# A change to a kernel

A Trainium2 kernel in Tile for eight cores. Each change is traced through the code before it is run; then its result is given, and at the end why.

## The inputs

From the reference program:

~~~python
kernel_name = 'mk_seq_preln_d1_jaxref_r8_37118f'
~~~

The reference program's inputs, by name, type and shape, before any split over the cores:

~~~text
L0_attn_x: bfloat16 [8, 512, 128]
L0_attn_w_q: bfloat16 [128, 1024]
L0_attn_w_kv: bfloat16 [128, 2048]
L0_attn_w_out: bfloat16 [1024, 128]
L0_attn_b_out: bfloat16 [128]
L0_attn_sort_w: bfloat16 [1, 12, 128, 64]
L0_ffn_attn_nw: bfloat16 [128]
L0_ffn_attn_nb: bfloat16 [128]
L0_ffn_wg: bfloat16 [128, 8]
L0_ffn_inter_w: bfloat16 [8, 128, 512]
L0_ffn_inter_b: bfloat16 [8, 512]
L0_ffn_output_w: bfloat16 [8, 512, 128]
L0_ffn_output_b: bfloat16 [8, 128]
L0_ffn_res_inter_w: bfloat16 [128, 512]
L0_ffn_res_inter_b: bfloat16 [512]
L0_ffn_res_output_w: bfloat16 [512, 128]
L0_ffn_res_output_b: bfloat16 [128]
L0_ffn_res_coef: bfloat16 [128, 2]
~~~

## The kernel

This version passes the check below.

~~~python
import numpy as np
import ml_dtypes
from concourse import bass, mybir
DT = mybir.dt
ACT = mybir.ActivationFunctionType
ALU = mybir.AluOpType
AX = mybir.AxisListType
ENG = mybir.EngineType
NEG = -30000.0
def input_shard_spec():
    return {"L0_attn_x": (("core_a", "core_b", "hbm"), None, None)}
def _consts():
    p = np.arange(128)
    ident = np.eye(128, dtype=np.float32)
    c = np.arange(64)
    u = (p % 32) // 8
    mask_s = np.where(((c[None, :] % 32) // 8) == u[:, None], 0.0, NEG)
    cb = c // 8
    d = cb[None, :] - u[:, None]
    mid = (d >= 0) & (d <= 2) & (c[None, :] < 48)
    first = mid & ~((p[:, None] < 32) & (c[None, :] < 8))
    last = mid & ~((p[:, None] >= 96) & (c[None, :] >= 40))
    ml = [np.where(m, 0.0, NEG) for m in (first, mid, last)]
    tri = (p[:, None] < p[None, :]).astype(np.float32)
    bf = ml_dtypes.bfloat16
    c1 = np.concatenate([ident.astype(bf).view(np.uint16), ident.astype(np.float16).view(np.uint16)], axis=1).view(bf)
    b16 = np.concatenate([-ident, mask_s] + ml + [tri, np.ones((128, 128))], axis=1).astype(bf)
    sel = np.zeros((128, 8, 128), np.float32)
    for e in range(8):
        sel[32 * (e % 4) + e, e, :] = 1.0
    bind = (p[:, None] // 8 == np.arange(16)[None, :]).astype(np.float32)
    rev = np.broadcast_to(8.0 - np.arange(8), (128, 8))
    f32 = np.concatenate([bind, rev, -np.ones((128, 128)), ident], axis=1)
    before = (np.arange(8)[None, :] < np.arange(8)[:, None]).astype(np.float32)
    return c1, b16, sel.reshape(128, 1024).astype(bf), f32.astype(np.float32), before.astype(np.float32)
def kernel(tc, ins, outs):
    nc = tc.nc
    F32, F16, BF = DT.float32, DT.float16, DT.bfloat16
    out = outs[0]
    c1_np, b16_np, sel_np, f32_np, before_np = _consts()
    c1_d = nc.inline_tensor(c1_np, name="c_c1")
    b16_d = nc.inline_tensor(b16_np, name="c_b16")
    sel_d = nc.inline_tensor(sel_np, name="c_sel")
    f32_d = nc.inline_tensor(f32_np, name="c_f32")
    bef_d = nc.inline_tensor(before_np, name="c_bef")
    pid = nc.sync.partition_id()
    with (
        tc.sbuf_pool(name="w", bufs=1) as W,
        tc.sbuf_pool(name="k", bufs=3) as K3,
        tc.psum_pool(name="ps", bufs=4) as PS,
        tc.psum_pool(name="pq", bufs=1) as PQ,
        tc.manual_schedule(engines={ENG.PE, ENG.Activation, ENG.DVE}),
    ):
        mm, act, V = nc.tensor.matmul, nc.scalar.activation, nc.vector
        def psum(shape=(128, 512), dtype=F32):
            return PS.tile(list(shape), dtype, tag="ps", name="ps")
        def quad():
            return PQ.tile([128, 4, 512], F32, tag="pq", name="pq")
        x_sb = W.tile([128, 4, 128], BF, name="x_sb")
        nc.sync.dma_start(x_sb[:], ins["L0_attn_x"][0].rearrange("(t p) d -> p t d", p=128))
        c1 = W.tile([128, 256], BF, name="c1")
        nc.scalar.dma_start(c1[:], c1_d[:, :])
        wq = W.tile([128, 1024], BF, name="wq")
        nc.sync.dma_start(wq[:], ins["L0_attn_w_q"][:, :])
        wk = W.tile([128, 1024], BF, name="wk")
        nc.scalar.dma_start(wk[:], ins["L0_attn_w_kv"][:, 0:1024])
        cf = W.tile([128, f32_np.shape[1]], F32, name="cf")
        nc.sync.dma_start(cf[:], f32_d[:, :])
        nc.scalar.preload_act_table_set("natural_log_exp_and_others")
        sw = W.tile([128, 2, 6, 64], BF, name="sw")
        sw_src = ins["L0_attn_sort_w"][0].rearrange("(q h) (s e) v -> h e s q v", h=2, s=2)
        for s in range(2):
            for h2 in range(2):
                nc.sync.dma_start(sw[h2 * 64:(h2 + 1) * 64, s], sw_src[h2, :, s])
        wv = W.tile([128, 1024], BF, name="wv")
        nc.sync.dma_start(wv[:], ins["L0_attn_w_kv"][:, 1024:2048])
        cb = W.tile([128, b16_np.shape[1]], BF, name="cb")
        nc.sync.dma_start(cb[:], b16_d[:, :])
        wo = W.tile([128, 8, 128], BF, name="wo")
        nc.sync.dma_start(wo[:], ins["L0_attn_w_out"].rearrange("(c p) d -> p c d", p=128))
        wgb = W.tile([128, 10], BF, name="wgb")
        nwb = W.tile([128, 2], BF, name="nwb")
        rbi = W.tile([128, 4], BF, name="rbi")
        bob = W.tile([128, 128], BF, name="bob")
        x32 = W.tile([128, 4, 128], F32, name="x32")
        epsb = W.tile([128, 2], F32, name="epsb")
        nc.gpsimd.memset(epsb[:, 0:1], 1e-5)
        nc.gpsimd.memset(epsb[:, 1:2], 1e-17)
        nc.gpsimd.tensor_copy(x32[:], x_sb[:])
        nc.gpsimd.dma_start(bob[:], ins["L0_attn_b_out"][:].partition_broadcast(128))
        nc.gpsimd.dma_start(wgb[:, 0:8], ins["L0_ffn_wg"][:, :])
        nc.gpsimd.dma_start(wgb[:, 8:10], ins["L0_ffn_res_coef"][:, :])
        nc.gpsimd.dma_start(nwb[:, 0:1], ins["L0_ffn_attn_nw"][:].unsqueeze(1))
        nc.gpsimd.dma_start(nwb[:, 1:2], ins["L0_ffn_attn_nb"][:].unsqueeze(1))
        nc.gpsimd.dma_start(rbi[:], ins["L0_ffn_res_inter_b"].rearrange("(c p) -> p c", p=128))
        bef = W.tile([1, 8], F32, name="bef")
        nc.sync.dma_start(bef[:], bef_d[bass.ds(pid, 1), :])
        wr1 = W.tile([128, 512], BF, name="wr1")
        nc.sync.dma_start(wr1[:], ins["L0_ffn_res_inter_w"][:, :])
        selt = W.tile([128, 8, 128], BF, name="selt")
        nc.sync.dma_start(selt[:], sel_d[:, :].rearrange("p (e m) -> p e m", e=8))
        w1 = W.tile([128, 8, 512], BF, name="w1")
        nc.sync.dma_start(w1[:], ins["L0_ffn_inter_w"].rearrange("e m i -> m e i"))
        b1 = W.tile([128, 512], BF, name="b1")
        b2 = W.tile([128, 128], BF, name="b2")
        w2 = W.tile([128, 4, 8, 128], BF, name="w2")
        w2_src = ins["L0_ffn_output_w"].rearrange("e (c p) d -> p c e d", p=128)
        for c in range(4):
            nc.sync.dma_start(w2[:, c], w2_src[:, c])
        wr2 = W.tile([128, 4, 128], BF, name="wr2")
        nc.sync.dma_start(wr2[:], ins["L0_ffn_res_output_w"].rearrange("(c p) d -> p c d", p=128))
        ident = c1[:, 0:128]
        i16 = c1[:, 128:256].bitcast(F16)
        negid = cb[:, 0:128]
        mask_s = cb[:, 128:192]
        mask_l = [cb[:, 192 + 64 * i:256 + 64 * i] for i in range(3)]
        tri = cb[:, 384:512]
        ones16 = cb[:, 512:640]
        bind = cf[:, 0:16]
        rev = cf[:, 16:24]
        neg1 = cf[:, 24:152]
        id32 = cf[:, 152:280]
        XA = W.tile([128, 13312], F16, name="XA")
        xnT = XA[:, 0:544]
        nc.gpsimd.memset(xnT[:, 0:8], 0.0)
        nc.gpsimd.memset(xnT[:, 520:544], 0.0)
        nc.gpsimd.memset(b1[:], 0.0)
        nc.gpsimd.memset(b2[:], 0.0)
        nc.sync.dma_start(b1[0:8], ins["L0_ffn_inter_b"][:, :])
        nc.sync.dma_start(b2[0:8], ins["L0_ffn_output_b"][:, :])
        nc.sync.dma_start(b2[8:9], ins["L0_ffn_res_output_b"][:].unsqueeze(0))
        fT = W.tile([128, 512], BF, name="fT")
        nc.gpsimd.memset(fT[:], 0.0)
        ohb = W.tile([128, 4, 128], BF, name="ohb")
        nc.gpsimd.memset(ohb[:], 0.0)
        nwf = W.tile([128, 2], F32, name="nwf")
        nc.gpsimd.tensor_copy(nwf[:], nwb[:])
        wg32 = W.tile([128, 10], F32, name="wg32")
        nc.gpsimd.tensor_copy(wg32[:], wgb[:])
        rbf = W.tile([128, 4], F32, name="rbf")
        nc.gpsimd.tensor_copy(rbf[:], rbi[:])
        xb32 = W.tile([128, 4, 128], F32, name="xb32")
        nc.gpsimd.tensor_tensor(xb32[:], x32[:], bob[:].unsqueeze(1).broadcast_to([128, 4, 128]), ALU.add)
        st = W.tile([128, 4, 6], F32, name="st")
        mv = W.tile([128, 4, 2], F32, name="mv")
        lnv = W.tile([128, 4], F32, name="lnv")
        rs = W.tile([128, 4], F32, name="rs")
        mr = W.tile([128, 4], F32, name="mr")
        brs = W.tile([128, 2, 4, 16], F32, name="brs")
        xn16 = W.tile([128, 4, 128], F16, name="xn16")
        for t in range(4):
            V.bn_stats(st[:, t], x_sb[:, t])
        for t in range(4):
            V.bn_aggr(mv[:, t], st[:, t])
        act(lnv[:], mv[:, :, 1], ACT.Ln, bias=epsb[:, 0:1])
        act(rs[:], lnv[:], ACT.Exp, scale=-0.5)
        for t in range(4):
            V.tensor_scalar(xn16[:, t], x_sb[:, t], mv[:, t, 0:1], rs[:, t:t + 1], ALU.subtract, ALU.mult)
        bind4 = bind.unsqueeze(1).broadcast_to([128, 4, 16])
        V.tensor_tensor(mr[:], mv[:, :, 0], rs[:], ALU.mult)
        V.tensor_tensor(brs[:, 0], bind4, rs[:].unsqueeze(2).broadcast_to([128, 4, 16]), ALU.mult)
        V.tensor_tensor(brs[:, 1], bind4, mr[:].unsqueeze(2).broadcast_to([128, 4, 16]), ALU.mult)
        wqT = W.tile([128, 8, 128], BF, name="wqT")
        wkT = W.tile([128, 8, 128], BF, name="wkT")
        ptq = psum((128, 8, 128), BF)
        for j in range(8):
            nc.tensor.transpose(ptq[:, j], wq[:, j * 128:(j + 1) * 128], ident)
        nc.scalar.copy(wqT[:], ptq[:])
        ptk = psum((128, 8, 128), BF)
        for j in range(8):
            nc.tensor.transpose(ptk[:, j], wk[:, j * 128:(j + 1) * 128], ident)
        V.tensor_copy(wkT[:], ptk[:])
        ptx = psum((128, 512), F16)
        for t in range(4):
            nc.tensor.transpose(ptx[:, t * 128:(t + 1) * 128], xn16[:, t], i16)
        V.tensor_copy(xnT[:, 8:520], ptx[:])
        xTp = W.tile([128, 8, 64], F16, name="xTp")
        nc.scalar.copy(xTp[:], ptx[:].rearrange("p (v t) -> p t v", t=8))
        xbT = W.tile([128, 64], F32, name="xbT")
        pxb = psum()
        for t in range(4):
            mm(pxb[:, t * 16:(t + 1) * 16], x32[:, t], brs[:, 0, t], start=(t == 0), stop=False, skip_group_check=True)
        mm(pxb[:, 0:64], neg1, brs[:, 1].rearrange("p t b -> p (t b)"), start=False, stop=True, skip_group_check=True)
        V.tensor_copy(xbT[:], pxb[:, 0:64])
        B32 = W.tile([128, 2, 6, 64], F32, name="B32")
        for h2 in range(2):
            pb = psum()
            rows = slice(h2 * 64, h2 * 64 + 64)
            for q in range(6):
                mm(pb[:, q * 64:(q + 1) * 64], wqT[rows, q + 2], sw[rows, 0, q], start=True, stop=False, skip_group_check=True)
                mm(pb[:, q * 64:(q + 1) * 64], wkT[rows, q + 2], sw[rows, 1, q], start=False, stop=True, skip_group_check=True)
            (V.tensor_copy if h2 else nc.scalar.copy)(B32[:, h2], pb[:, 0:384].rearrange("p (q v) -> p q v", q=6))
        A = W.tile([128, 16, 128], F16, name="A")
        Aq = A[:, :].rearrange("p (q h) d -> p q h d", h=2)
        def emit_A(g, ev):
            pa = psum()
            h2, lo = g % 2, (g // 2) * 4
            rows = slice(h2 * 64, h2 * 64 + 64)
            for j in range(4):
                mm(pa[:, j * 128:(j + 1) * 128], wqT[rows, lo + j], wkT[rows, lo + j], start=True, stop=True, skip_group_check=True)
            ev(Aq[:, lo:lo + 4, h2], pa[:].rearrange("p (j d) -> p j d", j=4))
        emit_A(0, nc.scalar.copy)
        emit_A(1, nc.scalar.copy)
        pr = psum()
        for h2 in range(2):
            mm(pr[h2 * 64:h2 * 64 + 64, 0:384], xbT[:], B32[:, h2].rearrange("p q v -> p (q v)"), start=True, stop=True)
        prv = pr[:, 0:384].rearrange("p (q v) -> p q v", q=6)
        rm = W.tile([128, 6], F32, name="rm")
        rx = W.tile([128, 6, 64], F32, name="rx")
        rr = W.tile([128, 6], F32, name="rr")
        R16 = W.tile([128, 6, 64], F16, name="R16")
        xnP = W.tile([128, 4, 128], F16, name="xnP")
        ptp = psum((128, 4, 128), F16)
        for m in range(4):
            nc.tensor.transpose(ptp[:, m], xTp[:, 2 * m:2 * m + 2].rearrange("p t v -> p (t v)"), i16)
        nc.scalar.copy(xnP[:], ptp[:])
        G = W.tile([128, 16, 512], F16, name="G")
        def emit_G(h, on_v):
            pg = psum()
            mm(pg[:], A[:, h], xnT[:, 8:520], start=True, stop=True)
            sc = 1.0 if h < 4 else 0.125
            if on_v:
                V.tensor_scalar(G[:, h], pg[:], sc, None, ALU.mult)
            else:
                act(G[:, h], pg[:], ACT.Copy, scale=sc)
        Xv = XA[:, 544:544 + 6144].rearrange("p (h u t) -> p t h u", h=12, t=8)
        def emit_Xr(half):
            for m in range(4):
                for t2 in range(2):
                    px = psum()
                    rows = slice(t2 * 64, t2 * 64 + 64)
                    mm(px[:, 0:384], xnP[rows, m], RT[rows, half * 3:half * 3 + 3].rearrange("p q u -> p (q u)"), start=True, stop=True)
                    dst = Xv[:, 2 * m + t2, half * 6:half * 6 + 6]
                    src = px[:, 0:384].rearrange("p (h u) -> p h u", h=6)
                    (V.tensor_copy if t2 else nc.scalar.copy)(dst, src)
        XT = W.tile([128, 4, 12, 128], F16, name="XT")
        def emit_XT(t):
            for k in range(2):
                pt = psum((128, 6, 128), F16)
                for j in range(6):
                    o = 544 + (6 * k + j) * 512 + t * 128
                    nc.tensor.transpose(pt[:, j], XA[:, o:o + 128], i16)
                V.tensor_copy(XT[:, t, 6 * k:6 * k + 6], pt[:])
        xs = W.tile([128, 2, 4, 128], F16, name="xs")
        def emit_xs():
            for s in range(2):
                pt = psum((128, 4, 128), F16)
                for t in range(4):
                    o = 32 * s + t * 128
                    nc.tensor.transpose(pt[:, t], xnT[:, o:o + 128], i16)
                V.tensor_copy(xs[:, s], pt[:])
        wvT = W.tile([128, 8, 128], BF, name="wvT")
        VO = W.tile([128, 16, 128], F16, name="VO")
        VOq = VO[:, :].rearrange("p (q h) d -> p q h d", h=2)
        def emit_wvT():
            pt = psum((128, 8, 128), BF)
            for j in range(8):
                nc.tensor.transpose(pt[:, j], wv[:, j * 128:(j + 1) * 128], ident)
            V.tensor_copy(wvT[:], pt[:])
        def emit_VO(g):
            pa = psum()
            h2, lo = g % 2, (g // 2) * 4
            rows = slice(h2 * 64, h2 * 64 + 64)
            for j in range(4):
                mm(pa[:, j * 128:(j + 1) * 128], wvT[rows, lo + j], wo[rows, lo + j], start=True, stop=True, skip_group_check=True)
            act(VOq[:, lo:lo + 4, h2], pa[:].rearrange("p (j d) -> p j d", j=4), ACT.Copy, scale=64.0)
        V.tensor_reduce(rm[:], prv, AX.X, ALU.max)
        V.tensor_scalar(rm[:], rm[:], 0.0, None, ALU.max)
        V.scalar_tensor_tensor(rx[:], prv, 0.0, rm[:].unsqueeze(2).broadcast_to([128, 6, 64]), ALU.max, ALU.subtract)
        act(rx[:], rx[:], ACT.Exp)
        emit_G(0, True)
        emit_G(1, False)
        emit_G(2, False)
        emit_A(2, nc.scalar.copy)
        emit_A(3, nc.scalar.copy)
        V.tensor_reduce(rr[:], rx[:], AX.X, ALU.add)
        V.reciprocal(rr[:], rr[:])
        V.tensor_tensor(R16[:], rx[:], rr[:].unsqueeze(2).broadcast_to([128, 6, 64]), ALU.mult)
        emit_G(3, False)
        RT = W.tile([128, 6, 128], F16, name="RT")
        ptr = psum((128, 6, 128), F16)
        for q in range(6):
            for t2 in range(2):
                nc.tensor.transpose(ptr[t2 * 64:t2 * 64 + 64, q], R16[:, q], i16)
        V.tensor_copy(RT[:], ptr[:])
        for h in range(4, 8):
            emit_G(h, h % 2 == 1)
        emit_Xr(0)
        x1 = W.tile([128, 4, 128], F32, name="x1")
        psv, Ps, PTs, mxs, o16s, oTs = {}, {}, {}, {}, {}, {}
        pov = {}
        GRP = ((0, 6), (6, 11), (11, 16))
        def emit_S(i):
            t, half = divmod(i, 2)
            ps = psum()
            pv = ps[:].rearrange("p (h j) -> p h j", h=8)
            psv[i] = pv
            if half == 0:
                ml = mask_l[0 if t == 0 else 2 if t == 3 else 1]
                mm(pv[:, 0:4], ident, ml.unsqueeze(1).broadcast_to([128, 4, 64]), start=True, stop=False, skip_group_check=True)
                mm(pv[:, 4:8], ident, mask_s.unsqueeze(1).broadcast_to([128, 4, 64]), start=False, stop=False, skip_group_check=True)
            else:
                mm(pv, ident, mask_s.unsqueeze(1).broadcast_to([128, 8, 64]), start=True, stop=False, skip_group_check=True)
            for hh in range(8):
                h = half * 8 + hh
                for b in range(4):
                    rows = slice(b * 32, b * 32 + 32)
                    tok = t * 128 + b * 32
                    gl = G[:, h, tok:tok + 32]
                    if h < 4:
                        mm(pv[rows, hh, 0:48], gl, xnT[:, tok:tok + 48], start=False, stop=False, skip_group_check=True)
                    else:
                        d = 536 + (h - 4) * 512
                        keys = XA[:, 8 + tok:8 + tok + 2 * d].rearrange("p (s c) -> p s c", s=2)[:, :, 0:32]
                        mm(pv[rows, hh].rearrange("p (s c) -> p s c", s=2), gl, keys, start=False, stop=False, skip_group_check=True)
        def emit_M(i):
            mxs[i] = K3.tile([128, 8], BF, name="mx")
            V.tensor_reduce(mxs[i][:], psv[i], AX.X, ALU.max)
        def emit_XE(i):
            mm(psv[i], negid, mxs[i][:].unsqueeze(2).broadcast_to([128, 8, 64]), start=False, stop=True, skip_group_check=True)
            Ps[i] = K3.tile([128, 8, 64], F16, name="P")
            act(Ps[i][:], psv[i], ACT.Exp)
        Pn = {}
        def emit_SUM(i):
            sm = K3.tile([128, 2, 8], F32, name="sm")
            V.tensor_reduce(sm[:, 0], Ps[i][:], AX.X, ALU.add)
            V.reciprocal(sm[:, 1], sm[:, 0])
            Pn[i] = K3.tile([128, 8, 64], F16, name="Pn")
            (V if i == 7 else nc.gpsimd).tensor_tensor(Pn[i][:], Ps[i][:], sm[:, 1].unsqueeze(2).broadcast_to([128, 8, 64]), ALU.mult)
        def emit_T(i):
            t, half = divmod(i, 2)
            if half == 0:
                PTs[t] = K3.tile([128, 16, 2, 32], F16, name="PT")
            V.transpose(PTs[t][:, half * 8:half * 8 + 8].rearrange("p h s q -> p (h s q)"), Pn[i][:].rearrange("p h j -> p (h j)"))
        def emit_AV(i):
            t, half = divmod(i, 2)
            PT = PTs[t]
            av = quad()
            avv = av[:, :, 0:256].rearrange("p b (h q) -> p b h q", q=32)
            B4 = [(b, slice(b * 32, b * 32 + 32)) for b in range(4)]
            if half == 0:
                for s in range(2):
                    for b, rows in B4:
                        mm(avv[:, b, 0:4], xs[rows, s, t], PT[rows, 0:4, s], start=(s == 0), stop=False, skip_group_check=True, tile_position=(b * 32, 0))
            lo = 4 if half == 0 else 0
            for b, rows in B4:
                mm(avv[:, b, lo:8], xn16[rows, t], PT[rows, half * 8 + lo:half * 8 + 8, 0], start=(half == 1), stop=False, skip_group_check=True, tile_position=(b * 32, 0))
            for hh in range(lo, 8):
                h = half * 8 + hh
                for b, rows in B4:
                    mm(avv[:, b, hh], XT[rows, t, h - 4], PT[rows, h, 1], start=False, stop=(hh == 7), skip_group_check=True, tile_position=(b * 32, 0))
            if half == 0:
                oTs[t] = K3.tile([128, 16, 4, 32], F16, name="oT")
            dst = oTs[t][:, half * 8:half * 8 + 8].rearrange("p h b q -> p b h q")
            if i == 7:
                nc.scalar.copy(dst[:, 0:2], avv[:, 0:2])
                V.tensor_copy(dst[:, 2:4], avv[:, 2:4])
            else:
                nc.scalar.copy(dst, avv)
        st2 = W.tile([128, 4, 6], F32, name="st2")
        mv2 = W.tile([128, 4, 2], F32, name="mv2")
        l2 = W.tile([128, 4, 2], F32, name="l2")
        rsz = W.tile([128, 4, 2], F32, name="rsz")
        z = W.tile([128, 4, 128], F32, name="z")
        a32 = W.tile([128, 512], F32, name="a32")
        a16 = W.tile([128, 512], BF, name="a16")
        base = W.tile([128, 4, 128], F32, name="base")
        bs = W.tile([128, 4, 2], F32, name="bs")
        lg = W.tile([128, 4, 10], F32, name="lg")
        def emit_W(t):
            pw = psum()
            for h in range(16):
                mm(pw[:, 0:128], oTs[t][:, h].rearrange("p b q -> p (b q)"), VO[:, h], start=(h == 0), stop=(h == 15))
            V.scalar_tensor_tensor(x1[:, t], pw[:, 0:128], 1.0 / 64.0, xb32[:, t], ALU.mult, ALU.add)
            V.bn_stats(st2[:, t], x1[:, t])
            V.bn_aggr(mv2[:, t], st2[:, t])
        def emit_L1(t):
            for k in range(2):
                act(l2[:, t, 1 - k:2 - k], mv2[:, t, 1:2], ACT.Ln, bias=epsb[:, 1 - k:2 - k])
            act(rsz[:, t], l2[:, t], ACT.Exp, scale=-0.5)
        def emit_Z(t, eng):
            eng.tensor_scalar(z[:, t], x1[:, t], mv2[:, t, 0:1], rsz[:, t, 1:2], ALU.subtract, ALU.mult)
        def emit_base(t):
            nc.gpsimd.tensor_scalar(bs[:, t, 0:1], rsz[:, t, 0:1], 1.0, None, ALU.add)
            nc.gpsimd.tensor_tensor(bs[:, t, 1:2], rsz[:, t, 0:1], mv2[:, t, 0:1], ALU.mult)
            nc.gpsimd.tensor_scalar(base[:, t], x1[:, t], bs[:, t, 0:1], bs[:, t, 1:2], ALU.mult, ALU.subtract)
        def emit_ZT(t):
            cols = slice(t * 128, t * 128 + 128)
            pz = psum()
            nc.tensor.transpose(pz[:, 0:128], z[:, t], id32)
            act(a32[:, cols], pz[:, 0:128], ACT.Identity, scale=nwf[:, 0:1], bias=nwf[:, 1:2])
            if t == 3:
                V.tensor_scalar(a16[:, cols], pz[:, 0:128], nwf[:, 0:1], nwf[:, 1:2], ALU.mult, ALU.add)
            else:
                nc.gpsimd.tensor_copy(a16[:, cols], a32[:, cols])
        def emit_LG(t):
            pl = psum()
            mm(pl[:, 0:10], a32[:, t * 128:(t + 1) * 128], wg32[:], start=True, stop=True)
            nc.scalar.copy(lg[:, t], pl[:, 0:10])
        emit_S(0)
        emit_M(0)
        emit_Xr(1)
        for h in range(8, 16):
            emit_G(h, h % 2 == 1)
        todo = {}
        def at(i, f, *a):
            todo.setdefault(i, []).append((f, a))
        for i in range(1, 10):
            if i <= 8:
                emit_XE(i - 1)
            if 2 <= i:
                emit_T(i - 2)
            for f, a in todo.pop(i, []):
                f(*a)
            if i < 8:
                emit_S(i)
                emit_M(i)
            if i <= 8:
                emit_SUM(i - 1)
            if i == 1:
                emit_xs()
                emit_XT(0)
                emit_wvT()
            if i in (2, 4, 6):
                emit_XT(i // 2)
            if i >= 2:
                emit_AV(i - 2)
                t, half = divmod(i - 2, 2)
                if half:
                    at(i + 1, emit_W, t)
                    at(i + 2, emit_L1, t)
                    at(i + 2, emit_Z, t, V if t >= 2 else nc.gpsimd)
                    at(i + 2, emit_base, t)
                    at(i + 3, emit_ZT, t)
                    at(i + 4, emit_LG, t)
            if i in (2, 3):
                emit_VO(2 * i - 4)
                emit_VO(2 * i - 3)
        m8 = W.tile([128, 4], F32, name="m8")
        m2 = W.tile([128, 4], F32, name="m2")
        s8 = W.tile([128, 4], F32, name="s8")
        s2 = W.tile([128, 4], F32, name="s2")
        r8 = W.tile([128, 4], F32, name="r8")
        ex = W.tile([128, 4, 10], F32, name="ex")
        oh = W.tile([128, 4, 8], F32, name="oh")
        f9 = W.tile([128, 4, 9], F32, name="f9")
        g1 = W.tile([128, 4], F32, name="g1")
        ohT = W.tile([128, 512], BF, name="ohT")
        ae = W.tile([128, 8, 512], BF, name="ae")
        g = W.tile([128, 4, 512], BF, name="g")
        rg = W.tile([128, 4, 512], BF, name="rg")
        ohv = ohb[:].rearrange("p t (r c) -> p t r c", c=32)
        def bc(a, n):
            return a.unsqueeze(2).broadcast_to([128, a.shape[1], n])
        def gate(lo, hi):
            n = hi - lo
            sl = slice(lo, hi)
            V.tensor_reduce(m8[:, sl], lg[:, sl, 0:8], AX.X, ALU.max)
            V.tensor_tensor(oh[:, sl], lg[:, sl, 0:8], bc(m8[:, sl], 8), ALU.is_equal)
            V.tensor_tensor(oh[:, sl], oh[:, sl], rev.unsqueeze(1).broadcast_to([128, n, 8]), ALU.mult)
            V.tensor_reduce(s8[:, sl], oh[:, sl], AX.X, ALU.max)
            V.tensor_tensor(ohv[:, sl, :, 0:8], oh[:, sl].unsqueeze(2).broadcast_to([128, n, 4, 8]),
                            s8[:, sl].unsqueeze(2).unsqueeze(3).broadcast_to([128, n, 4, 8]), ALU.is_equal)
            pt = psum((128, 512), BF)
            for t in range(lo, hi):
                nc.tensor.transpose(pt[:, t * 128:(t + 1) * 128], ohb[:, t], ident)
            V.tensor_copy(ohT[:, lo * 128:hi * 128], pt[:, lo * 128:hi * 128])
        L = {}
        def expand(lo, hi):
            n = (hi - lo) * 128
            cols = slice(lo * 128, hi * 128)
            for jj in range(2):
                ps = [psum(), psum()]
                for j in range(2 * jj, 2 * jj + 2):
                    rows = slice(j * 32, j * 32 + 32)
                    for r in range(2):
                        mm(ps[j % 2][:, r * n:(r + 1) * n], selt[rows, r * 4 + j], ohT[rows, cols], start=(r == 0), stop=True,
                           tile_position=(j * 32, 0), skip_group_check=True)
                for j in range(2 * jj, 2 * jj + 2):
                    aej = ae[:].rearrange("p (r j) c -> p j r c", j=4)[:, j, :, cols]
                    V.tensor_tensor(aej, ps[j % 2][:, 0:2 * n].rearrange("p (r c) -> p r c", r=2),
                                    a16[:, cols].unsqueeze(1).broadcast_to([128, 2, n]), ALU.mult)
        EORD = (0, 4, 1, 5, 2, 6, 3, 7)
        def l1(c, lo, hi, es=EORD):
            cols = slice(lo * 128, hi * 128)
            if lo == 0 and c == 0:
                L[0] = quad()
            mm(L[0][:, c, cols], b1[:, c * 128:(c + 1) * 128], ohT[:, cols], start=(lo == 0), stop=False, skip_group_check=True)
            for e in es:
                mm(L[0][:, c, cols], w1[:, e, c * 128:(c + 1) * 128], ae[:, e, cols], start=False, stop=(e == 7), skip_group_check=True)
        def run(i, skip=()):
            for f, a in todo.pop(i, []):
                f(*a)
        run(10)
        gate(0, 2)
        expand(0, 2)
        run(11)
        l1(0, 0, 2)
        run(12)
        l1(1, 0, 2)
        gate(2, 3)
        l1(2, 0, 2)
        run(13)
        l1(3, 0, 2)
        expand(2, 3)
        gate(3, 4)
        pc = psum()
        for t in range(4):
            mm(pc[:, 0:8], ones16, ohb[:, t, 0:8], start=(t == 0), stop=(t == 3))
        cnt = W.tile([1, 8], F32, name="cnt")
        nc.scalar.copy(cnt[:], pc[0:1, 0:8])
        V.tensor_tensor(m2[:], lg[:, :, 8], lg[:, :, 9], ALU.max)
        nc.gpsimd.tensor_tensor(ex[:, :, 0:8], lg[:, :, 0:8], bc(m8[:], 8), ALU.subtract)
        nc.gpsimd.tensor_tensor(ex[:, :, 8:10], lg[:, :, 8:10], bc(m2[:], 2), ALU.subtract)
        act(ex[:], ex[:], ACT.Exp)
        expand(3, 4)
        for c in range(4):
            l1(c, 2, 3)
        nc.gpsimd.tensor_copy(oh[:], ohb[:, :, 0:8])
        plc = psum()
        lv = plc[:, 0:32].rearrange("p (t e) -> p t e", e=8)
        first = True
        for t in range(4):
            for s in range(t):
                mm(lv[:, t], ones16, ohb[:, s, 0:8], start=first, stop=False, skip_group_check=True)
                first = False
            mm(lv[:, t], tri, ohb[:, t, 0:8], start=first, stop=True, skip_group_check=True)
            first = False
        for c in range(4):
            l1(c, 3, 4)
            act(g[:, c], L[0][:, c], ACT.Gelu_apprx_tanh)
        allc = W.tile([1, 8, 8], F32, name="allc")
        with tc.collective(replica_groups=[list(range(8))], shared_outs=[allc[:]], sems=1) as cc:
            (recv,) = cc.sems
            inc = cc.remote_dma_broadcast_einops(allc[:], cnt[:], remote_sem=recv, repeat="R p f -> S p R f")
            cc.wait_inc(recv, inc, acquire=[allc[:]])
        V.tensor_reduce(s8[:], ex[:, :, 0:8], AX.X, ALU.add)
        V.tensor_reduce(s2[:], ex[:, :, 8:10], AX.X, ALU.add)
        V.reciprocal(r8[:], s8[:])
        V.reciprocal(s2[:], s2[:])
        V.tensor_tensor(f9[:, :, 8], ex[:, :, 8], s2[:], ALU.mult)
        V.tensor_tensor(g1[:], ex[:, :, 9], s2[:], ALU.mult)
        V.tensor_tensor(g1[:], g1[:], r8[:], ALU.mult)
        am = W.tile([1, 8, 8], F32, name="am")
        off = W.tile([1, 8], F32, name="off")
        V.tensor_tensor(am[:], allc[:], bef[:].unsqueeze(2).broadcast_to([1, 8, 8]), ALU.mult)
        V.tensor_reduce(off[:], am[:].rearrange("p r e -> p e r"), AX.X, ALU.add, negate=True)
        def emit_R1():
            q1 = quad()
            for c in range(4):
                mm(q1[:, c], wr1[:, c * 128:(c + 1) * 128], a16[:], start=True, stop=True)
                act(rg[:, c], q1[:, c], ACT.Gelu_apprx_tanh, bias=rbf[:, c:c + 1])
        py, p2 = {}, {}
        def y(t, cs):
            tok = slice(t * 128, t * 128 + 128)
            if cs[0] == 0:
                if t in (1, 3):
                    q1 = quad()
                    py[t] = [q1[:, 0], q1[:, 1]]
                else:
                    py[t] = [psum()[:], psum()[:]]
            for c in cs:
                for eh in range(2):
                    mm(py[t][eh], g[:, c, tok], w2[:, c, eh * 4:eh * 4 + 4].rearrange("p e d -> p (e d)"), start=(c == 0), stop=(c == 3))
        ym, y2 = {}, {}
        def yr(t):
            tok = slice(t * 128, t * 128 + 128)
            p2[t] = psum()
            for c in range(4):
                mm(p2[t][:, 0:128], rg[:, c, tok], wr2[:, c], start=(c == 0), stop=(c == 3))
        def yev(t):
            ym[t] = K3.tile([128, 9, 128], BF, name="ym")
            y2[t] = K3.tile([128, 4, 128], BF, name="y2")
            for eh in range(2):
                V.tensor_tensor(ym[t][:, eh * 4:eh * 4 + 4], py[t][eh].rearrange("p (e d) -> p e d", e=4),
                                f9[:, t, eh * 4:eh * 4 + 4].unsqueeze(2).broadcast_to([128, 4, 128]), ALU.mult)
            V.tensor_tensor(y2[t][:], ym[t][:, 0:4], ym[t][:, 4:8], ALU.add)
        fin = W.tile([128, 4, 128], BF, name="fin")
        def yfin(t):
            tok = slice(t * 128, t * 128 + 128)
            act(ym[t][:, 8], p2[t][:, 0:128], ACT.Copy, scale=f9[:, t, 8:9])
            pfin = psum()
            mm(pfin[:, 0:128], fT[:, tok], b2[:], start=True, stop=False)
            for e in range(4):
                mm(pfin[:, 0:128], ident, y2[t][:, e], start=False, stop=False)
            mm(pfin[:, 0:128], ident, ym[t][:, 8], start=False, stop=True)
            V.tensor_tensor(fin[:, t], pfin[:, 0:128], base[:, t], ALU.add)
        y(0, (0, 1, 2, 3))
        mm(plc[:, 32:40], neg1[0:1, :], off[:], start=False, stop=True, skip_group_check=True)
        loc = W.tile([128, 4, 8], F32, name="loc")
        offb = W.tile([128, 8], F32, name="offb")
        V.tensor_copy(offb[:], plc[:, 32:40])
        V.tensor_tensor(loc[:], lv, offb[:].unsqueeze(1).broadcast_to([128, 4, 8]), ALU.add)
        V.tensor_tensor(loc[:], loc[:], oh[:], ALU.mult)
        V.tensor_reduce(s2[:], loc[:], AX.X, ALU.add)
        V.tensor_scalar(s2[:], s2[:], 511.5, None, ALU.is_lt)
        V.tensor_tensor(g1[:], g1[:], s2[:], ALU.mult)
        V.tensor_tensor(f9[:, :, 0:8], oh[:], bc(g1[:], 8), ALU.mult)
        emit_R1()
        yev(0)
        y(1, (0, 1, 2, 3))
        pf = psum()
        for t in range(4):
            nc.tensor.transpose(pf[0:9, t * 128:(t + 1) * 128], f9[:, t], id32)
        V.tensor_copy(fT[0:9, :], pf[0:9, :])
        yr(0)
        yr(1)
        yev(1)
        yfin(0)
        y(2, (0, 1, 2, 3))
        yr(2)
        yfin(1)
        yev(2)
        y(3, (0, 1, 2, 3))
        yr(3)
        yfin(2)
        yev(3)
        yfin(3)
        every = W.tile([128, 8, 512], BF, name="every")
        with tc.collective(replica_groups=[list(range(8))], shared_outs=[every[:]], sems=1) as cc:
            (recv,) = cc.sems
            inc = cc.remote_dma_broadcast_einops(every[:], fin[:].rearrange("p t d -> p (t d)"), remote_sem=recv, repeat="R p f -> S p R f")
            cc.wait_inc(recv, inc, acquire=[every[:]])
        nc.sync.dma_start(out.rearrange("r (t p) d -> p r t d", p=128), every[:].rearrange("p r (t d) -> p r t d", t=4))
~~~

## The check

Each version is built for the chip and then run in the instruction-level simulator with its race detector on. The run must end, and the outputs must be finite and agree with the reference within bounds. A version can fail by a data race, a semaphore race, a deadlock, NaN or inf, wrong values, a read of memory that it has not written, or a refusal by the build. The simulator fills memory that was never written with NaN and refuses most reads of bytes that still belong to an earlier tile. Tile gives a tile its slot at its first write; tiles of one tag take their slots in the order in which the code first writes them, while other ready work may be reordered; a deadlock over slots is found when the kernel is built.

## Change 1, to the kernel above

~~~diff
--- before.py
+++ after.py
@@ -48,14 +48,14 @@
         tc.sbuf_pool(name="w", bufs=1) as W,
         tc.sbuf_pool(name="k", bufs=3) as K3,
         tc.psum_pool(name="ps", bufs=4) as PS,
-        tc.psum_pool(name="pq", bufs=1) as PQ,
+        tc.psum_pool(name="pq", bufs=2) as PQ,
         tc.manual_schedule(engines={ENG.PE, ENG.Activation, ENG.DVE}),
     ):
         mm, act, V = nc.tensor.matmul, nc.scalar.activation, nc.vector
         def psum(shape=(128, 512), dtype=F32):
             return PS.tile(list(shape), dtype, tag="ps", name="ps")
-        def quad():
-            return PQ.tile([128, 4, 512], F32, tag="pq", name="pq")
+        def pair():
+            return PQ.tile([128, 2, 512], F32, tag="pq", name="pq")
         x_sb = W.tile([128, 4, 128], BF, name="x_sb")
         nc.sync.dma_start(x_sb[:], ins["L0_attn_x"][0].rearrange("(t p) d -> p t d", p=128))
         c1 = W.tile([128, 256], BF, name="c1")
@@ -215,24 +215,24 @@
             nc.tensor.transpose(ptp[:, m], xTp[:, 2 * m:2 * m + 2].rearrange("p t v -> p (t v)"), i16)
         nc.scalar.copy(xnP[:], ptp[:])
         G = W.tile([128, 16, 512], F16, name="G")
-        def emit_G(h, on_v):
-            pg = psum()
-            mm(pg[:], A[:, h], xnT[:, 8:520], start=True, stop=True)
-            sc = 1.0 if h < 4 else 0.125
+        def emit_G(k, on_v):
+            pg = pair()
+            for j in range(2):
+                mm(pg[:, j], A[:, 2 * k + j], xnT[:, 8:520], start=True, stop=True)
+            sc = 1.0 if k < 2 else 0.125
             if on_v:
-                V.tensor_scalar(G[:, h], pg[:], sc, None, ALU.mult)
+                V.tensor_scalar(G[:, 2 * k:2 * k + 2], pg[:], sc, None, ALU.mult)
             else:
-                act(G[:, h], pg[:], ACT.Copy, scale=sc)
+                act(G[:, 2 * k:2 * k + 2], pg[:], ACT.Copy, scale=sc)
         Xv = XA[:, 544:544 + 6144].rearrange("p (h u t) -> p t h u", h=12, t=8)
-        def emit_Xr(half):
-            for m in range(4):
-                for t2 in range(2):
-                    px = psum()
-                    rows = slice(t2 * 64, t2 * 64 + 64)
-                    mm(px[:, 0:384], xnP[rows, m], RT[rows, half * 3:half * 3 + 3].rearrange("p q u -> p (q u)"), start=True, stop=True)
-                    dst = Xv[:, 2 * m + t2, half * 6:half * 6 + 6]
-                    src = px[:, 0:384].rearrange("p (h u) -> p h u", h=6)
-                    (V.tensor_copy if t2 else nc.scalar.copy)(dst, src)
+        def emit_Xr(half, m, on_v):
+            px = pair()
+            for t2 in range(2):
+                rows = slice(t2 * 64, t2 * 64 + 64)
+                mm(px[:, t2, 0:384], xnP[rows, m], RT[rows, half * 3:half * 3 + 3].rearrange("p q u -> p (q u)"), start=True, stop=True)
+            dst = Xv[:, 2 * m:2 * m + 2, half * 6:half * 6 + 6]
+            src = px[:, :, 0:384].rearrange("p t (h u) -> p t h u", h=6)
+            (V.tensor_copy if on_v else nc.scalar.copy)(dst, src)
         XT = W.tile([128, 4, 12, 128], F16, name="XT")
         def emit_XT(t):
             for k in range(2):
@@ -240,7 +240,7 @@
                 for j in range(6):
                     o = 544 + (6 * k + j) * 512 + t * 128
                     nc.tensor.transpose(pt[:, j], XA[:, o:o + 128], i16)
-                V.tensor_copy(XT[:, t, 6 * k:6 * k + 6], pt[:])
+                (V.tensor_copy if k else nc.scalar.copy)(XT[:, t, 6 * k:6 * k + 6], pt[:])
         xs = W.tile([128, 2, 4, 128], F16, name="xs")
         def emit_xs():
             for s in range(2):
@@ -268,24 +268,23 @@
         V.tensor_scalar(rm[:], rm[:], 0.0, None, ALU.max)
         V.scalar_tensor_tensor(rx[:], prv, 0.0, rm[:].unsqueeze(2).broadcast_to([128, 6, 64]), ALU.max, ALU.subtract)
         act(rx[:], rx[:], ACT.Exp)
-        emit_G(0, True)
+        emit_G(0, False)
         emit_G(1, False)
-        emit_G(2, False)
         emit_A(2, nc.scalar.copy)
-        emit_A(3, nc.scalar.copy)
         V.tensor_reduce(rr[:], rx[:], AX.X, ALU.add)
         V.reciprocal(rr[:], rr[:])
         V.tensor_tensor(R16[:], rx[:], rr[:].unsqueeze(2).broadcast_to([128, 6, 64]), ALU.mult)
-        emit_G(3, False)
         RT = W.tile([128, 6, 128], F16, name="RT")
         ptr = psum((128, 6, 128), F16)
         for q in range(6):
             for t2 in range(2):
                 nc.tensor.transpose(ptr[t2 * 64:t2 * 64 + 64, q], R16[:, q], i16)
         V.tensor_copy(RT[:], ptr[:])
-        for h in range(4, 8):
-            emit_G(h, h % 2 == 1)
-        emit_Xr(0)
+        emit_A(3, V.tensor_copy)
+        emit_G(2, False)
+        emit_G(3, True)
+        for m in range(4):
+            emit_Xr(0, m, m % 2 == 1)
         x1 = W.tile([128, 4, 128], F32, name="x1")
         psv, Ps, PTs, mxs, o16s, oTs = {}, {}, {}, {}, {}, {}
         pov = {}
@@ -335,28 +334,27 @@
         def emit_AV(i):
             t, half = divmod(i, 2)
             PT = PTs[t]
-            av = quad()
-            avv = av[:, :, 0:256].rearrange("p b (h q) -> p b h q", q=32)
+            avs = [pair(), pair()]
             B4 = [(b, slice(b * 32, b * 32 + 32)) for b in range(4)]
+            def o(b, h0, h1):
+                return avs[b // 2][:, b % 2, h0 * 32:h1 * 32].rearrange("p (h q) -> p h q", q=32)
             if half == 0:
                 for s in range(2):
                     for b, rows in B4:
-                        mm(avv[:, b, 0:4], xs[rows, s, t], PT[rows, 0:4, s], start=(s == 0), stop=False, skip_group_check=True, tile_position=(b * 32, 0))
+                        mm(o(b, 0, 4), xs[rows, s, t], PT[rows, 0:4, s], start=(s == 0), stop=False, skip_group_check=True, tile_position=(b * 32, 0))
             lo = 4 if half == 0 else 0
             for b, rows in B4:
-                mm(avv[:, b, lo:8], xn16[rows, t], PT[rows, half * 8 + lo:half * 8 + 8, 0], start=(half == 1), stop=False, skip_group_check=True, tile_position=(b * 32, 0))
+                mm(o(b, lo, 8), xn16[rows, t], PT[rows, half * 8 + lo:half * 8 + 8, 0], start=(half == 1), stop=False, skip_group_check=True, tile_position=(b * 32, 0))
             for hh in range(lo, 8):
                 h = half * 8 + hh
                 for b, rows in B4:
-                    mm(avv[:, b, hh], XT[rows, t, h - 4], PT[rows, h, 1], start=False, stop=(hh == 7), skip_group_check=True, tile_position=(b * 32, 0))
+                    mm(o(b, hh, hh + 1), XT[rows, t, h - 4], PT[rows, h:h + 1, 1], start=False, stop=(hh == 7), skip_group_check=True, tile_position=(b * 32, 0))
             if half == 0:
                 oTs[t] = K3.tile([128, 16, 4, 32], F16, name="oT")
-            dst = oTs[t][:, half * 8:half * 8 + 8].rearrange("p h b q -> p b h q")
-            if i == 7:
-                nc.scalar.copy(dst[:, 0:2], avv[:, 0:2])
-                V.tensor_copy(dst[:, 2:4], avv[:, 2:4])
-            else:
-                nc.scalar.copy(dst, avv)
+            for k in range(2):
+                dst = oTs[t][:, half * 8:half * 8 + 8, 2 * k:2 * k + 2].rearrange("p h b q -> p b h q")
+                src = avs[k][:, :, 0:256].rearrange("p b (h q) -> p b h q", q=32)
+                (V.tensor_copy if i == 7 and k else nc.scalar.copy)(dst, src)
         st2 = W.tile([128, 4, 6], F32, name="st2")
         mv2 = W.tile([128, 4, 2], F32, name="mv2")
         l2 = W.tile([128, 4, 2], F32, name="l2")
@@ -399,40 +397,41 @@
             nc.scalar.copy(lg[:, t], pl[:, 0:10])
         emit_S(0)
         emit_M(0)
-        emit_Xr(1)
-        for h in range(8, 16):
-            emit_G(h, h % 2 == 1)
+        for m in range(4):
+            emit_Xr(1, m, m % 2 == 1)
+        for k in range(4, 8):
+            emit_G(k, k % 2 == 1)
         todo = {}
         def at(i, f, *a):
             todo.setdefault(i, []).append((f, a))
-        for i in range(1, 10):
-            if i <= 8:
-                emit_XE(i - 1)
-            if 2 <= i:
-                emit_T(i - 2)
+        def run(i):
             for f, a in todo.pop(i, []):
                 f(*a)
-            if i < 8:
-                emit_S(i)
-                emit_M(i)
-            if i <= 8:
-                emit_SUM(i - 1)
+        def tile_tail(t, i):
+            at(i, emit_W, t)
+            at(i + 1, emit_L1, t)
+            at(i + 1, emit_Z, t, V if t == 3 else nc.gpsimd)
+            at(i + 1, emit_base, t)
+            at(i + 2, emit_ZT, t)
+            at(i + 3, emit_LG, t)
+        for t in range(4):
+            tile_tail(t, 2 * t + 5)
+        for i in range(1, 8):
+            emit_XE(i - 1)
+            emit_S(i)
+            emit_M(i)
+            emit_SUM(i - 1)
+            if i >= 2:
+                emit_T(i - 2)
             if i == 1:
                 emit_xs()
                 emit_XT(0)
                 emit_wvT()
             if i in (2, 4, 6):
                 emit_XT(i // 2)
-            if i >= 2:
-                emit_AV(i - 2)
-                t, half = divmod(i - 2, 2)
-                if half:
-                    at(i + 1, emit_W, t)
-                    at(i + 2, emit_L1, t)
-                    at(i + 2, emit_Z, t, V if t >= 2 else nc.gpsimd)
-                    at(i + 2, emit_base, t)
-                    at(i + 3, emit_ZT, t)
-                    at(i + 4, emit_LG, t)
+            if i >= 3:
+                emit_AV(i - 3)
+            run(i)
             if i in (2, 3):
                 emit_VO(2 * i - 4)
                 emit_VO(2 * i - 3)
@@ -483,18 +482,25 @@
         EORD = (0, 4, 1, 5, 2, 6, 3, 7)
         def l1(c, lo, hi, es=EORD):
             cols = slice(lo * 128, hi * 128)
-            if lo == 0 and c == 0:
-                L[0] = quad()
-            mm(L[0][:, c, cols], b1[:, c * 128:(c + 1) * 128], ohT[:, cols], start=(lo == 0), stop=False, skip_group_check=True)
+            if lo == 0 and c % 2 == 0:
+                L[c // 2] = pair()
+            o = L[c // 2][:, c % 2, cols]
+            mm(o, b1[:, c * 128:(c + 1) * 128], ohT[:, cols], start=(lo == 0), stop=False, skip_group_check=True)
             for e in es:
-                mm(L[0][:, c, cols], w1[:, e, c * 128:(c + 1) * 128], ae[:, e, cols], start=False, stop=(e == 7), skip_group_check=True)
-        def run(i, skip=()):
-            for f, a in todo.pop(i, []):
-                f(*a)
+                mm(o, w1[:, e, c * 128:(c + 1) * 128], ae[:, e, cols], start=False, stop=(e == 7), skip_group_check=True)
+        emit_XE(7)
+        emit_T(6)
+        emit_SUM(7)
+        emit_AV(5)
+        run(8)
+        emit_T(7)
+        emit_AV(6)
+        run(9)
         run(10)
+        emit_AV(7)
         gate(0, 2)
+        run(11)
         expand(0, 2)
-        run(11)
         l1(0, 0, 2)
         run(12)
         l1(1, 0, 2)
@@ -528,7 +534,8 @@
             first = False
         for c in range(4):
             l1(c, 3, 4)
-            act(g[:, c], L[0][:, c], ACT.Gelu_apprx_tanh)
+        for c in range(4):
+            act(g[:, c], L[c // 2][:, c % 2], ACT.Gelu_apprx_tanh)
         allc = W.tile([1, 8, 8], F32, name="allc")
         with tc.collective(replica_groups=[list(range(8))], shared_outs=[allc[:]], sems=1) as cc:
             (recv,) = cc.sems
@@ -545,18 +552,19 @@
         off = W.tile([1, 8], F32, name="off")
         V.tensor_tensor(am[:], allc[:], bef[:].unsqueeze(2).broadcast_to([1, 8, 8]), ALU.mult)
         V.tensor_reduce(off[:], am[:].rearrange("p r e -> p e r"), AX.X, ALU.add, negate=True)
-        def emit_R1():
-            q1 = quad()
-            for c in range(4):
-                mm(q1[:, c], wr1[:, c * 128:(c + 1) * 128], a16[:], start=True, stop=True)
-                act(rg[:, c], q1[:, c], ACT.Gelu_apprx_tanh, bias=rbf[:, c:c + 1])
+        def emit_R1(k):
+            q1 = pair()
+            for c in range(2 * k, 2 * k + 2):
+                mm(q1[:, c % 2], wr1[:, c * 128:(c + 1) * 128], a16[:], start=True, stop=True)
+            for c in range(2 * k, 2 * k + 2):
+                act(rg[:, c], q1[:, c % 2], ACT.Gelu_apprx_tanh, bias=rbf[:, c:c + 1])
         py, p2 = {}, {}
         def y(t, cs):
             tok = slice(t * 128, t * 128 + 128)
             if cs[0] == 0:
-                if t in (1, 3):
-                    q1 = quad()
-                    py[t] = [q1[:, 0], q1[:, 1]]
+                if t:
+                    q1 = pair()
+                    py[t] = [q1[:, 0], q1[:, 1], q1]
                 else:
                     py[t] = [psum()[:], psum()[:]]
             for c in cs:
@@ -571,9 +579,13 @@
         def yev(t):
             ym[t] = K3.tile([128, 9, 128], BF, name="ym")
             y2[t] = K3.tile([128, 4, 128], BF, name="y2")
-            for eh in range(2):
-                V.tensor_tensor(ym[t][:, eh * 4:eh * 4 + 4], py[t][eh].rearrange("p (e d) -> p e d", e=4),
-                                f9[:, t, eh * 4:eh * 4 + 4].unsqueeze(2).broadcast_to([128, 4, 128]), ALU.mult)
+            if t:
+                V.tensor_tensor(ym[t][:, 0:8], py[t][2][:].rearrange("p k (e d) -> p (k e) d", e=4),
+                                f9[:, t, 0:8].unsqueeze(2).broadcast_to([128, 8, 128]), ALU.mult)
+            else:
+                for eh in range(2):
+                    V.tensor_tensor(ym[t][:, eh * 4:eh * 4 + 4], py[t][eh].rearrange("p (e d) -> p e d", e=4),
+                                    f9[:, t, eh * 4:eh * 4 + 4].unsqueeze(2).broadcast_to([128, 4, 128]), ALU.mult)
             V.tensor_tensor(y2[t][:], ym[t][:, 0:4], ym[t][:, 4:8], ALU.add)
         fin = W.tile([128, 4, 128], BF, name="fin")
         def yfin(t):
@@ -585,7 +597,10 @@
                 mm(pfin[:, 0:128], ident, y2[t][:, e], start=False, stop=False)
             mm(pfin[:, 0:128], ident, ym[t][:, 8], start=False, stop=True)
             V.tensor_tensor(fin[:, t], pfin[:, 0:128], base[:, t], ALU.add)
-        y(0, (0, 1, 2, 3))
+        y(0, (0, 1))
+        emit_R1(0)
+        y(0, (2, 3))
+        emit_R1(1)
         mm(plc[:, 32:40], neg1[0:1, :], off[:], start=False, stop=True, skip_group_check=True)
         loc = W.tile([128, 4, 8], F32, name="loc")
         offb = W.tile([128, 8], F32, name="offb")
@@ -596,7 +611,6 @@
         V.tensor_scalar(s2[:], s2[:], 511.5, None, ALU.is_lt)
         V.tensor_tensor(g1[:], g1[:], s2[:], ALU.mult)
         V.tensor_tensor(f9[:, :, 0:8], oh[:], bc(g1[:], 8), ALU.mult)
-        emit_R1()
         yev(0)
         y(1, (0, 1, 2, 3))
         pf = psum()
~~~

### Trace

1. Hunks in order.
   - Pools: `pq` goes from one [128,4,512] F32 slot to two [128,2,512] slots; `quad()` becomes `pair()`.
   - `emit_G`, `emit_Xr`: two heads, or two t values, per `pq` tile, with one evacuation.
   - `emit_XT`: the k=0 copy moves to ScalarE.
   - Prologue: G and A calls regrouped; A(3) is evacuated by VectorE after RT.
   - `emit_AV`: two `pair()` tiles and a helper `o(b, h0, h1)`.
   - Attention loop: runs 1..7, AV lags by three, `tile_tail` fills `todo`, and `run` moves up.
   - `l1`: `L[0]` and `L[1]` are pairs. A drain sequence stands before `run(10)`, and `run(11)` moves.
   - Gelu, R1, y, yev: gelus follow all `l1`; R1 splits into halves; y(1..3) use pairs; `yev` becomes one multiply for t>0.

2. PSUM space. `ps` has four one-bank slots (512 × 4 B = 2 KiB). `pq` has two slots of 2 × 2 KiB, which is four banks. The total is eight banks, exactly what the Trainium skill's PSUM page gives per partition. Space closes.

3. `emit_G(k)`: is the head and scale mapping kept? k=0 and k=1 give heads 0..3, and `1.0 if k < 2` matches the old `h < 4`. Last trip k=7: heads 14 and 15. Each matmul fills one bank `pg[:, j]`, 512 columns. A(0) and A(1) fill `Aq[:, 0:4]`, heads 0..7, before G(0) and G(1). A(2) and A(3), heads 8..15, are evacuated before G(4). Every read of A has a prior writer.

4. `emit_Xr(half, m)`: `Xv[:, 2*m:2*m+2, half*6:half*6+6]` has shape [128,2,6,64], and `px[:, :, 0:384]` rearranged has the same. m=0 covers t 0 and 1; m=3 covers 6 and 7; both halves are called for m 0..3. RT is copied before the first call. Complete coverage.

5. `emit_AV`: does any bank serve two row tiles? b=0 gives `avs[0][:,0]`, b=1 `avs[0][:,1]`, b=2 `avs[1][:,0]`, b=3 `avs[1][:,1]`: four banks, one per row tile, so the row-tile collision rule is met. For half 0, the s=0 matmul over heads 0..3 has `start=True` and is the first in its bank. Later ones have `start=False`, so heads 4..7 find cleared bits and overwrite. `PT[rows, h:h+1, 1]` is [32,1,32], matching `o(b, hh, hh+1)`. The evacuation has [128,2,8,32] on both sides.

6. Slots for the loop. At i, `emit_XE(i-1)` frees the score bank after its Exp, then `emit_S(i)` takes one; one `ps` slot is held across trips and three remain. M(i-1) precedes XE(i-1) in code order, so the in-order engines do not cross. T(i-2) reads `Pn[i-2]`, made at trip i-1 by `emit_SUM(i-2)`. AV(i-3) reads PT from T(i-3), one trip earlier. At i=3, AV(0) uses T(0) from i=2 and XT(0) from i=1. At i=7, AV(4) uses XT(2) from i=4. After the loop, T(6), AV(5), T(7), AV(6), AV(7) cover the rest. No cycle found.

7. Slots for the expert part. AV(7) releases both pairs through its copies. `l1` then holds `L[0]` and `L[1]` until the gelus, and no `pair()` call lies between. `emit_R1(0)` needs an L slot; its releasing acts precede it on ScalarE. y(1) takes the slot that R1(0)'s acts free, and y(2) the slot of R1(1). y(3) follows `yev(1)`. On `ps`, y(0) holds two and `plc` one, leaving a fourth; `yev(0)` precedes `pf`. Then `pf`, `p2[0]`, `p2[1]` and `pfin` fit four slots. No deadlock appears.

8. `yev` for t>0: `rearrange("p k (e d) -> p (k e) d", e=4)` merges k stride 512 with e stride 128, and 4 × 128 = 512, so the merge is legal. The gates `f9[:, t, 0:8]` give eight values. One tensor operand is in PSUM, which the PSUM rule for VectorE allows.

9. Now the `todo` table. `tile_tail(t, 2 * t + 5)` schedules W at i, L1/Z/base at i+1, ZT at i+2, LG at i+3:
   - t=0: W 5, L1 6, ZT 7, LG 8.
   - t=1: W 7, L1 8, ZT 9, LG 10.
   - t=2: W 9, L1 10, ZT 11, LG 12.
   - t=3: W 11, L1 12, ZT 13, LG 14.

   The runs are `run(i)` for 1..7, then 8, 9, 10, 11, 12, 13. W(0) at 5 follows AV(1) at i=4; W(1) at 7 follows AV(3) at 6; W(2) at 9 follows AV(5); W(3) at 11 follows AV(7). Those orders hold. `gate(0, 2)` follows `run(10)`, so LG(0) and LG(1) exist. `gate(2, 3)` follows `run(12)`, so LG(2) exists.

10. Is there a `run(14)`? After `run(13)` the unchanged lines are `l1(3, 0, 2)`, `expand(2, 3)`, `gate(3, 4)`, and then `pc = psum()`. No later line calls `run` or touches `todo`. In the old schedule AV(7) was emitted at i=9, so `at(i + 4, emit_LG, t)` put LG(3) at 13, which `run(13)` executed. The new table puts it at 14. `emit_LG(3)` therefore never runs.

11. Who else writes `lg[:, 3]`? The only writer is `nc.scalar.copy(lg[:, t], pl[:, 0:10])` in `emit_LG`. There is no memset of `lg`. `gate(3, 4)` executes `V.tensor_reduce(m8[:, sl], lg[:, sl, 0:8], AX.X, ALU.max)` with `sl` = 3:4. The tile has a slot since LG(0), but its last ten columns per partition (40 bytes) have no writer. `V.tensor_tensor(m2[:], lg[:, :, 8], lg[:, :, 9], ALU.max)` and the two `ex` subtractions read them too. Those bytes hold the NaN fill, since `lg` sits in the `bufs=1` pool under its own name.

12. Other reads of tile 3: ZT(3) at 13 writes `a32` and `a16` columns 384..511 before `expand(3, 4)`, and `base[:, 3]` and `z[:, 3]` come at 12. Only `lg[:, 3]` is missing.

13. Weighing. PSUM space, bank use, slot order and shapes close in steps 2 to 8. The missing LG(3) is certain on every schedule and first met at the `m8` reduction of `gate(3, 4)`: a read of never-written SBUF. NaN in `m8`, `ex` and the outputs would be its consequence, so E is the near alternative label. The forecast is a failure by reading unwritten memory.

Verdict before the run: it reads memory that it has not written, or goes out of bounds (chance of passing: 3 in 100).

### Result

The version read memory that it had not written, or went out of bounds.

~~~text
concourse.bass_interp.WorkerFailure: Worker process crashed during simulation: 1 (exit code 1), 2 (exit code 1), 3 (exit code 1), 4 (exit code 1), 5 (exit code 1), 6 (exit code 1), 7 (exit code 1), 8 (exit code 1)
Worker 1 raised RuntimeError: Attempt to read data for sbuf tensor lg_383 (id: 70) accessed memory that's uninitialized
(The other workers' errors are in this exception's `raised`, and on stderr.)
~~~

## Trying a fix

Steps 10 and 11 found it: tensor `lg_383`, reported uninitialized by worker 1, is `lg`, whose tile 3 is never filled because `emit_LG(3)` sits at 14 and no `run(14)` exists. The repair must run it before `gate(3, 4)`; `run(14)` there keeps the new table.

~~~diff
--- before.py
+++ after.py
@@ -510,4 +510,5 @@
         l1(3, 0, 2)
         expand(2, 3)
+        run(14)
         gate(3, 4)
         pc = psum()
~~~

Entry 14 holds only `emit_LG(3)`. Its `a32` columns come from `emit_ZT(3)` in `run(13)`, and `gate(3, 4)` follows it, so all four tiles of `lg` are written. One more `ps` tile is taken; the multiplies of `expand(2, 3)` free slots without waiting for it, so no cycle appears. The total stays eight banks. What remains is a value or ordering fault in the regrouped code that the early stop hid. Chance of passing: 90 in 100.

The patched version passed the check.

The run confirms that the missing `emit_LG(3)` was the only fault the check finds; the patched version was not run on a chip. The added line cures it: `lg[:, 3]` gets its writer before `gate(3, 4)` reads it. It takes one more `ps` tile and gives up no part of the change. Booking the entry at 13, behind ZT(3), would also have served.

## Why change 1 failed

The deciding rule is that every SBUF byte that a VectorE instruction such as this `tensor_reduce` reads needs an earlier writer; it comes from the check. Before the change the last trip of the loop booked the last logits copy within the printed `run` calls, so all four tiles had one. A chip would be harmed too: by the code, tile 3's expert choice and gates would come from whatever bytes SBUF held. Not run on a chip.

The trace in hindsight. Steps 9 to 11 decided it and hold: the sixteen slot numbers that step 9 lists, recounted, agree with the code, and so does step 11's count, 10 × 4 B = 40 bytes.

The failing version was built and reached the simulator, and a deadlock over slots is found at the build, so the finding of no deadlock in steps 6 and 7 is borne out. Its run stopped at the read and settled nothing about the final values. The patched version passed with the rest of the change in place, which supports those steps and the bank and shape steps 2 to 5 and 8.

To carry over. When a change shifts a table of deferred emissions, list every slot that is booked, the last tile's last one included, and check that some call drains each before the first read of what it writes.
